# A change to a kernel

A Trainium2 kernel in raw Bass. Each change is traced through the code before it is run; then its result is given, and at the end why.

## The inputs

From the reference program:

~~~python
kernel_name = 'mk_adj_preln_d2_adj_r2_a67a7a'
_drawn_inputs = setup_inputs
def setup_inputs(seed: int=0):
    np.random.seed(seed)
    _w = jnp.asarray
    def _rec_inputs():
        import jax
        import jax.numpy as jnp
        _gk = jax.random.key(seed)
        x = -0.0005207 + 1.001 * jax.random.normal(jax.random.fold_in(_gk, 1), (4096, 128), jnp.float32)
        _a = jax.random.bernoulli(jax.random.fold_in(_gk, 2), 0.00390625, (4096, 4096))
        adj = _a.astype(jnp.int32)
        return (x, adj)
    x, adj = _rec_inputs()
    def _L0_gnn_setup():
        import jax, jax.numpy as jnp
        import numpy as np
        NEG_INF = -9000000000000000.0
        key = jax.random.key(seed)
        k1, k2, k3, k4 = jax.random.split(key, 4)
        N, F_IN, F_OUT = (4096, 128, 128)
        x = jax.random.normal(k1, (N, F_IN), dtype=jnp.float32)
        adj = jax.random.randint(k2, (N, N), 0, 2, dtype=jnp.int32)
        W = jax.random.normal(k3, (F_OUT, F_IN), dtype=jnp.float32) * (1.0 / np.sqrt(F_IN))
        a = jax.random.normal(k4, (2 * F_OUT,), dtype=jnp.float32) * (1.0 / np.sqrt(2 * F_OUT))
        return {'x': x, 'adj': adj, 'W': W, 'a': a}
    _L0_gnn_all = _L0_gnn_setup()
    _L0_gnn_in = {k: v for k, v in _L0_gnn_all.items() if k in ('W', 'a')}
    del _L0_gnn_all
    def _L1_gnn_setup():
        import jax, jax.numpy as jnp
        import numpy as np
        N = 4096
        IN_FEATS = 128
        OUT_FEATS = 128
        key = jax.random.key(seed)
        k_adj, k_x, k_att, k_w = jax.random.split(key, 4)
        adjacency = jax.random.randint(k_adj, (N, N), 0, 2, dtype=jnp.int32)
        inputs = jax.random.normal(k_x, (N, IN_FEATS), dtype=jnp.float32)
        attention_projection = jax.random.normal(k_att, (N, N), dtype=jnp.float32)
        W = jax.random.normal(k_w, (IN_FEATS, OUT_FEATS), dtype=jnp.float32) / np.sqrt(IN_FEATS)
        b = jnp.zeros((OUT_FEATS,), dtype=jnp.float32)
        return {'adjacency': adjacency, 'inputs': inputs, 'attention_projection': attention_projection, 'W': W, 'b': b}
    _L1_gnn_all = _L1_gnn_setup()
    _L1_gnn_in = {k: v for k, v in _L1_gnn_all.items() if k in ('W', 'b')}
    del _L1_gnn_all
    return {'x': x, 'adj': adj, 'L0_gnn_W': _L0_gnn_in['W'], 'L0_gnn_a': _L0_gnn_in['a'], 'L1_gnn_W': _L1_gnn_in['W'], 'L1_gnn_b': _L1_gnn_in['b']}
def setup_inputs(seed=0):
    import zlib
    import numpy as np
    out = dict(_drawn_inputs(seed))
    spreads = {'L1_gnn_b': (0.0, 0.553)}
    factors = {}
    for name, (base, spread) in spreads.items():
        noise = np.random.default_rng([zlib.crc32(name.encode()), seed]).standard_normal(out[name].shape)
        drawn = base * np.exp(spread * noise) if base else spread * noise
        out[name] = jnp.asarray(drawn.astype(out[name].dtype))
    for name, factor in factors.items():
        out[name] = (out[name] * factor).astype(out[name].dtype)
    return out
~~~

## The kernel

This version passes the check below. Parts that the changes do not touch are left out, as marked.

~~~python
from contextlib import ExitStack
import concourse.bass as bass
from concourse import mybir
ALU = mybir.AluOpType
ACT = mybir.ActivationFunctionType
F32 = mybir.dt.float32
F16 = mybir.dt.float16
F8 = mybir.dt.float8e4
U8 = mybir.dt.uint8
U32 = mybir.dt.uint32
I32 = mybir.dt.int32
AX_X = mybir.AxisListType.X
P = 128
N = 4096
F = 128
NJ = N // P
IG = 512
NG = N // IG
NB = IG // P
CJ = 4
NCH = NJ // CJ
HJ = 2
RAW = 4
CH = CJ * IG
SLOTS = 5
SPILL = NG - SLOTS
ONE = 0x38
SC = 4096.0
EPS = 1e-5
W = F + 1
XQ = 4
QB = NJ // XQ
HF = 4
NT = 4
SI_CHUNK = 3
KACT0, KACT = 2, 1
BIG = 2.0 ** 120
def ds(start, size):
    return bass.ds(start, size)
def wait_next(eng, sem, level, step):
    eng.wait_ge(sem, level)
    eng.reg_add(level, level, step)
def gat_sum_kernel(nc, x_in, adj_in, w0_in, w0t_in, a_in, w1_in, b1_in, out, spill, s_dram):
    with ExitStack() as ctx:
        def sb(name, shape, dt):
            return ctx.enter_context(nc.sbuf_tensor(name, shape, dt))
        def ps(name):
            return ctx.enter_context(nc.psum_tensor(name, [P, 512], F32))
        def sem(name):
            return ctx.enter_context(nc.semaphore(name))
        M = sb("M", [P, SLOTS * NJ * IG], U8)
        raw = sb("raw", [P, RAW * HJ * IG], I32)
        key = sb("key", [P, 2 * CH], U8)
        pos = sb("pos", [P, 2 * CH], U8)
        neg = sb("neg", [P, 2 * CH], U8)
        s_row = sb("s_row", [P, N], F32)
        s_now = sb("s_now", [P, IG], F32)
        XAB = sb("XAB", [P, 2 * NJ * 2 * W], F16)
        XA = XAB[:, 0:NJ * 2 * W].rearrange("p (j k w) -> p j k w", k=2, w=W)
        XB = XAB[:, NJ * 2 * W:].rearrange("p (j k w) -> p j k w", k=2, w=W)
        h2 = sb("h2", [P, NJ * 2 * F], F16)
        x = sb("x", [P, NJ * F], F32)
        ident = sb("ident", [P, P], F32)
        ones = sb("ones", [P, P], F32)
        w0 = sb("w0", [P, F], F32)
        w0t = sb("w0t", [P, F], F32)
# ... lines 67 to 82 left out
        S = sb("S", [P, 1], F32)
# ... lines 84 to 87 left out
        Es = sb("Es", [P, 2 * NJ], F32)
        lone = sb("lone", [P, W], F32)
# ... lines 90 to 106 left out
        acc = [ps(f"acc{b}") for b in range(NB)]
        aux = [ps(f"aux{b}") for b in range(4)]
# ... lines 109 to 112 left out
        raw_here = [sem(f"raw_here{b}") for b in range(RAW)]
        slot_free = sem("slot_free")
        mask_made = sem("mask_made")
# ... lines 116 to 119 left out
        consts = sem("consts")
# ... lines 121 to 140 left out
        row_here = sem("row_here")
# ... lines 142 to 154 left out
        lone_summed = sem("lone_summed")
        lone_made = sem("lone_made")
# ... lines 157 to 168 left out
        block_summed = sem("block_summed")
        xab_made = sem("xab_made")
        u_high = sem("u_high")
# ... lines 172 to 186 left out
        EPI = 3
# ... lines 188 to 190 left out
        def back_of(g):
            w = NJ * IG
            if g < 2:
                return XAB[:, :].bitcast(U8)[:, g * w:(g + 1) * w]
            return s_row[:, :].bitcast(U8)
        block = ctx.enter_context(nc.Block())
        @block.sync
        def _(sp):
# ... lines 199 to 201 left out
            def load(g, h):
                b = h % RAW
                sp.dma_start(raw[:, b * HJ * IG:(b + 1) * HJ * IG],
                             adj_in[ds(g * P, P), h * HJ * IG:(h + 1) * HJ * IG]).then_inc(raw_here[b], 16)
            for h in range(RAW):
                load(0, h)
# ... lines 208 to 210 left out
            for h in range(RAW, 2 * NCH):
                sp.wait_ge(mask_made, h - RAW + 1)
                load(0, h)
            with sp.Fori(1, NG) as g:
                for h in range(2 * NCH):
                    sp.wait_ge(mask_made, g * 2 * NCH + (h - RAW + 1))
                    load(g, h)
            for g in range(NG):
# ... lines 219 to 224 left out
        def _(pool):
            p = nc.gpsimd
            p.memset(half[:, :], -0.5).then_inc(consts, 1)
            p.memset(ones[:, :], 1.0).then_inc(consts, 1)
            p.memset(lone[:, F:W], float(N)).then_inc(consts, 1)
            p.memset(ident[:, :], 0.0).then_inc(consts, 1)
            pool.wait_ge(consts, 4)
            p.affine_select(out=ident[:, :], in_=ident[:, :], compare_op=ALU.not_equal, fill=1.0,
                            base=0, pattern=[[-1, P]], channel_multiplier=1).then_inc(ident_made, 1)
            p.memset(freed[:, 0:1], 0.0).then_inc(slot_free, SLOTS)
            def x_deviations(q):
                r = slice(q * QB, (q + 1) * QB)
                pool.wait_ge(x_stats, q + 1)
                p.tensor_scalar(ve[:, r], mv3[:, r, 1], EPS, 1.0, ALU.add, ALU.mult).then_inc(pool_pro, 1)
                pool.wait_ge(pool_pro, q + 1)
                p.tensor_tensor(rs[:, r], ve[:, r], half[:, :], ALU.pow).then_inc(x_devs, 1)
            def four(t, c):
                return t[:, c * IG:(c + 1) * IG].rearrange("p (b f) -> p b f", f=F)
            def spread(t, o):
                return t[:, o:o + NB].unsqueeze(2).to_broadcast([P, NB, F])
            def sum_hn(c):
                pool.wait_ge(hc_made, c + 1)
                if c == 0:
                    p.tensor_tensor(four(hsum, 0), four(hc, 0), spread(rs, 0), ALU.mult).then_inc(hsum_made, 1)
                    return
                pool.wait_ge(hsum_made, c)
                p.tensor_tensor(four(hn4, 0), four(hc, c), spread(rs, c * NB), ALU.mult).then_inc(hn4_made, 1)
                pool.wait_ge(hn4_made, c)
                p.tensor_tensor(hsum, hsum, hn4, ALU.add).then_inc(hsum_made, 1)
            def scaled_f(m):
                c, k = divmod(m, 2)
                if m >= HF:
                    pool.wait_ge(xab_made, m - HF + 1)
                p.tensor_tensor(four(hf, m % HF), four(hc, c), spread(Gs, k * NJ + c * NB),
                                ALU.mult).then_inc(hf_made, 1)
# ... lines 260 to 277 left out
            def spill_group(g):
                w = NJ * IG
                pool.wait_ge(mask_made, (g + 1) * 2 * NCH)
                pool.dma_start(spill[:, g * w:(g + 1) * w], M[:, g * w:(g + 1) * w]).then_inc(spilled, 16)
            def deviations(g):
                pool.wait_ge(var_made, g + 1)
                p.tensor_scalar(gve[:, :], gmv3[:, :, 1], EPS, 1.0, ALU.add, ALU.mult).then_inc(pool_epi, 1)
                p.tensor_scalar(gnm[:, :], gmv3[:, :, 0], -SC, 0.0, ALU.mult, ALU.add).then_inc(devs_made, 1)
                pool.wait_ge(pool_epi, g + 1)
                p.tensor_tensor(grs[:, :], gve[:, :], half[:, 0:NB], ALU.pow).then_inc(devs_made, 1)
# ... lines 288 to 290 left out
            pool.wait_ge(spilled, 16 * SPILL)
            pool.wait_ge(neg_made, SPILL * NCH)
            p.memset(freed[:, 1:2], 0.0).then_inc(slot_free, SPILL)
            for g in range(SPILL, NG - 1):
                deviations(g)
            pool.wait_ge(block_summed, NG * NCH * NB)
            for g in range(SPILL):
                w = NJ * IG
# ... lines 299 to 301 left out
        def _(act):
# ... lines 303 to 305 left out
            act.wait_ge(wa_summed, 1)
            a(wa[:, :], aux[3][:, 0:2 * F + 2], ACT.Copy).then_inc(wa_made, 1)
            for q in range(XQ):
                act.wait_ge(nm_made, q + 1)
                for j in range(q * QB, (q + 1) * QB):
                    ins = a(hc[:, j * F:(j + 1) * F], x[:, j * F:(j + 1) * F], ACT.Relu, bias=nm[:, j:j + 1])
                    if j % NB == NB - 1:
                        ins.then_inc(hc_made, 1)
                if q == 0:
                    act.wait_ge(ht_turned, 1)
                    a(hT[:, 0:IG], acc[0][:, :], ACT.Copy).then_inc(ht_by_act, 1)
                if q == 1:
                    act.wait_ge(si_turned, 1)
                    a(s_turned[0:NB, :], aux[0][0:NB, 0:P], ACT.Copy).then_inc(s_turned_made, 1)
            def row_for_keys(g):
                act.wait_ge(act_keys, g * NCH)
                a(s_now[:, :], s_row[:, ds(g * IG, IG)], ACT.Copy).then_inc(row_now, 1)
            def keys_free(g, c, t):
                if c == 0:
                    act.wait_ge(row_now, g + 1)
                if not (isinstance(t, int) and t < 2):
                    act.wait_ge(neg_made, t - 1)
            def keys(c, n=KACT):
                o = (c % 2) * CH
                for k in range(n):
                    j = c * CJ + k
                    last = a(key[:, o + k * IG:o + (k + 1) * IG].bitcast(F8), s_now[:, :], ACT.Relu,
                             bias=bsj[:, j:j + 1], scale=BIG, saturate=False)
                last.then_inc(act_keys, 1)
            def masks(g, c):
                for k in range(2):
                    h = 2 * c + k
                    b = h % RAW
                    act.wait_ge(raw_here[b], 16 * (g * (2 * NCH // RAW) + h // RAW + 1))
                    a(M[:, ds((g % SLOTS) * (NJ * IG) + h * HJ * IG, HJ * IG)],
                      raw[:, b * HJ * IG:(b + 1) * HJ * IG],
                      ACT.Copy, scale=float(ONE)).then_inc(mask_made, 1)
            def high_parts(g):
                for b in range(NB):
                    act.wait_ge(block_summed, g * (NCH * NB) + ((NCH - 1) * NB + b + 1))
                    a(u[:, b * W:(b + 1) * W], acc[b][:, 0:W], ACT.Copy,
                      scale=Es[:, ds(g * NB + b, 1)]).then_inc(u_high, 1)
            def turned(g):
                act.wait_ge(u_turned, g + 1)
                a(uT[:, :], aux[2][:, :], ACT.Copy).then_inc(ut_here, 1)
            def centred(g):
                act.wait_ge(devs_made, 2 * g + 2)
                for b in range(NB):
                    last = a(tt[:, b * F:(b + 1) * F], x[:, ds(g * IG + b * F, F)], ACT.Relu,
                             bias=gnm[:, b:b + 1], scale=SC)
                last.then_inc(act_scaled, 1)
                act.wait_ge(act_scaled, g + 1)
                for b in range(NB):
                    last = a(h2[:, ds(g * 2 * IG + 2 * b * F, F)], tt[:, b * F:(b + 1) * F], ACT.Copy,
                             scale=grs[:, b:b + 1])
                last.then_inc(act_high, 1)
            def high_of_f(m):
                c, k = divmod(m, 2)
                if m == 0:
                    act.wait_ge(hf_first, 1)
                else:
                    act.wait_ge(hf_made, m)
                a((XA, XB)[k][:, c * NB:(c + 1) * NB, 0, 0:F],
                  hf[:, (m % HF) * IG:(m % HF + 1) * IG].rearrange("p (b f) -> p b f", f=F),
                  ACT.Copy).then_inc(xab_high, 1)
            act.wait_ge(row_summed, 1)
            a(s_row[:, 0:IG], aux[0][:, :], ACT.Copy).then_inc(row_made, 1)
            a(s_now[:, :], aux[0][:, :], ACT.Copy).then_inc(row_now, 1)
            masks(0, 0)
            act.wait_ge(sj_made, 2)
            keys_free(0, 0, 0)
            keys(0, KACT0)
            act.wait_ge(less_max, 1)
            a(Fs[:, 0:NJ], et[:, 0:NJ], ACT.Exp).then_inc(f_made, 1)
            a(Fs[:, NJ:], et[:, 0:NJ], ACT.Exp, scale=0.2).then_inc(f_made, 1)
            for c in range(NCH):
                high_of_f(2 * c)
                high_of_f(2 * c + 1)
                if c == 0:
                    masks(0, 1)
                if c + 1 < NCH:
                    keys_free(0, c + 1, c + 1)
                    keys(c + 1, KACT0)
                if c + 2 < NCH:
                    masks(0, c + 2)
                if c == SI_CHUNK:
                    act.wait_ge(si_turned, 2)
                    a(s_turned[:, :], aux[0][0:NJ, 0:P], ACT.Copy).then_inc(s_turned_made, 1)
                    act.wait_ge(s_turned_made, 2)
                    act.dma_start(s_dram.rearrange("(j p) -> j p", p=P), s_turned[:, :]).then_inc(row_sent, 16)
                if c == SI_CHUNK + 1:
                    act.wait_ge(e_args, 1)
                    a(Es[:, :], et[:, NJ:3 * NJ], ACT.Exp).then_inc(e_made, 1)
                    act.wait_ge(row_sent, 16)
                    act.dma_start(s_row[:, IG:], s_dram[IG:].partition_broadcast(P)).then_inc(row_here, 16)
            act.wait_ge(row_here, 16)
            act.wait_ge(e_made, 1)
            with act.Fori(1, NG) as g:
                act.wait_ge(slot_free, g + 1)
                row_for_keys(g)
                for c in range(NCH):
                    keys_free(g, c, g * NCH + c)
                    masks(g, c)
                    keys(c)
                    if c == 1:
                        high_parts(g - 1)
                    if c == 3:
                        turned(g - 1)
                    if c == 7:
                        centred(g - 1)
            high_parts(NG - 1)
            turned(NG - 1)
            centred(NG - 1)
            for n in range(NG):
                act.wait_ge(agg_summed, n + 1)
                if n >= 1:
                    act.wait_ge(y_made, n)
                a(uT[:, :], aux[n % 2][:, :], ACT.Copy, scale=1.0 / SC).then_inc(agg_here, 1)
        @block.vector
        def _(dve):
# ... lines 426 to 431 left out
            def step(ins):
                n[0] += 1
                ins.then_inc(dve_pro, 1)
            def settle():
                dve.wait_ge(dve_pro, n[0])
# ... lines 437 to 439 left out
            def statistics(q):
                r = slice(q * QB, (q + 1) * QB)
                dve.wait_ge(x_here[q], 16)
                for j in range(q * QB, (q + 1) * QB):
                    last = v.bn_stats(st[:, j * 6:(j + 1) * 6], x[:, j * F:(j + 1) * F])
                last.then_inc(stats_made, 1)
                dve.wait_ge(stats_made, q + 1)
                for j in range(q * QB, (q + 1) * QB):
                    last = v.bn_aggr(mv[:, 2 * j:2 * j + 2], st[:, j * 6:(j + 1) * 6])
                last.then_inc(x_stats, 1)
                dve.wait_ge(x_stats, q + 1)
                v.tensor_scalar(nm[:, r], mv3[:, r, 0], -1.0, None, ALU.mult).then_inc(nm_made, 1)
            sums = [0]
            def scores(k, j0, j1):
                if sums[0]:
                    dve.wait_ge(scores_made, sums[0])
                sums[0] += 1
                for j in range(j0, j1):
                    last = v.tensor_tensor_reduce(
                        out=products[:, j % QB * F:(j % QB + 1) * F], in0=hc[:, j * F:(j + 1) * F],
                        in1=wa[:, k * F:(k + 1) * F], scale=1.0, scalar=0.0, op0=ALU.mult, op1=ALU.add,
                        accum_out=s_raw[:, k * NJ + j:k * NJ + j + 1])
                last.then_inc(scores_made, 1)
            def turned_x(g):
                dve.wait_ge(ht_turned, g + 1)
                v.tensor_copy(hT[:, g * IG:(g + 1) * IG], acc[g][:, :]).then_inc(ht_by_dve, 1)
            cols = aux[1][:, 0:2 * NT * NB].rearrange("p (j k) -> p j k", k=2)
            sj = s_cols[:, NJ:2 * NJ]
# ... lines 468 to 478 left out
            dve.wait_ge(wa_made, 1)
            dve.wait_ge(hc_made, early // NB + 2)
            scores(1, early, early + QB)
            for g in range(NT + 2, NG):
                dve.wait_ge(hc_made, g + 1)
                scores(1, g * NB, (g + 1) * NB)
            dve.wait_ge(cols_summed, NT)
            dve.wait_ge(x_devs, XQ)
            step(v.tensor_tensor(sj[:, 0:early], cols[:, :, 1], rs[:, 0:early], ALU.mult))
            dve.wait_ge(scores_made, sums[0])
            step(v.tensor_tensor(sj[:, early:], s_raw[:, NJ + early:2 * NJ], rs[:, early:], ALU.mult))
            settle()
            step(v.reduce_max(smx[:, :], sj, AX_X))
# ... lines 492 to 494 left out
            v.tensor_scalar(nsj[:, :], sj, -1.0, None, ALU.mult).then_inc(sj_made, 1)
            def keys(g, c, t, n=KACT):
                o = (c % 2) * CH
                for k in range(n, CJ):
                    j = c * CJ + k
                    last = v.tensor_scalar(key[:, o + k * IG:o + (k + 1) * IG], s_row[:, ds(g * IG, IG)],
                                           nsj[:, j:j + 1], float(ONE), ALU.is_gt, ALU.mult)
                last.then_inc(keys_made, 1)
            def low_of_f(m):
                c, k = divmod(m, 2)
                X = (XA, XB)[k]
                dve.wait_ge(xab_high, m + 1)
                v.tensor_tensor(X[:, c * NB:(c + 1) * NB, 1, 0:F],
                                hf[:, (m % HF) * IG:(m % HF + 1) * IG].rearrange("p (b f) -> p b f", f=F),
                                X[:, c * NB:(c + 1) * NB, 0, 0:F], ALU.subtract).then_inc(xab_made, 1)
            def split(g, c, t):
                o = (c % 2) * CH
                m = M[:, ds((g % SLOTS) * (NJ * IG) + c * CH, CH)].bitcast(U32)
                dve.wait_ge(mask_made, t * 2 + 2)
                dve.wait_ge(act_keys, t + 1)
                if not (isinstance(t, int) and t < 2):
                    dve.wait_ge(block_summed, (t - 1) * NB)
                dve.wait_ge(keys_made, t + 1)
                v.tensor_tensor(pos[:, o:o + CH].bitcast(U32), m, key[:, o:o + CH].bitcast(U32),
                                ALU.bitwise_and).then_inc(pos_made, 1)
                dve.wait_ge(pos_made, t + 1)
                v.tensor_tensor(neg[:, o:o + CH].bitcast(U32), m, pos[:, o:o + CH].bitcast(U32),
                                ALU.bitwise_xor).then_inc(neg_made, 1)
            def gather(g):
                for b in range(NB):
                    dve.wait_ge(u_high, g * NB + b + 1)
                    ub = u[:, b * W:(b + 1) * W]
                    v.scalar_tensor_tensor(ub, acc[b][:, W:2 * W], Es[:, ds(g * NB + b, 1)], ub,
                                           ALU.mult, ALU.add).then_inc(u_low, 1)
                    dve.wait_ge(u_low, g * NB + b + 1)
                    v.scalar_tensor_tensor(ub, acc[b][:, 2 * W:3 * W], Es[:, ds(g * NB + (NJ + b), 1)], ub,
                                           ALU.mult, ALU.add).then_inc(u_made, 1)
            def complete(g):
                uw = u[:, :].rearrange("p (b w) -> p b w", w=W)
                dve.wait_ge(u_made, g * NB + NB)
                v.tensor_scalar(z[:, :], uw[:, :, F], 0.0, None, ALU.is_equal).then_inc(dve_epi, 1)
                dve.wait_ge(dve_epi, g * EPI + 1)
                for b in range(NB):
                    ub = u[:, b * W:(b + 1) * W]
                    last = v.scalar_tensor_tensor(ub, lone[:, :], z[:, b:b + 1], ub, ALU.mult, ALU.add)
                last.then_inc(u_whole, 1)
                dve.wait_ge(u_whole, g + 1)
                v.reciprocal(rv[:, :], uw[:, :, F]).then_inc(dve_epi, 1)
            def residual(g):
                dve.wait_ge(att_made, g + 1)
                dve.wait_ge(dve_epi, g * EPI + 2)
                for b in range(NB):
                    xb = x[:, ds(g * IG + b * F, F)]
                    last = v.scalar_tensor_tensor(xb, aux[3][:, b * F:(b + 1) * F], rv[:, b:b + 1], xb,
                                                  ALU.mult, ALU.add)
                last.then_inc(x1_made, 1)
                if isinstance(g, int):
                    dve.wait_ge(x1_made, g + 1)
                else:
                    wait_next(dve, x1_made, x1_due, 1)
                for b in range(NB):
                    last = v.bn_stats(gst[:, b * 6:(b + 1) * 6], x[:, ds(g * IG + b * F, F)])
                last.then_inc(dve_epi, 1)
                if isinstance(g, int):
                    dve.wait_ge(dve_epi, g * EPI + 3)
                else:
                    wait_next(dve, dve_epi, stats_due, EPI)
                for b in range(NB):
                    last = v.bn_aggr(gmv[:, 2 * b:2 * b + 2], gst[:, b * 6:(b + 1) * 6])
                last.then_inc(var_made, 1)
            def low_normal(g):
                dve.wait_ge(act_high, g + 1)
                for b in range(NB):
                    last = v.scalar_tensor_tensor(h2[:, ds(g * 2 * IG + (2 * b + 1) * F, F)],
                                                  tt[:, b * F:(b + 1) * F], grs[:, b:b + 1],
                                                  h2[:, ds(g * 2 * IG + 2 * b * F, F)],
                                                  ALU.mult, ALU.subtract)
                last.then_inc(h2_made, 1)
            dve.wait_ge(row_made, 1)
            dve.wait_ge(sj_made, 2)
            keys(0, 0, 0, KACT0)
            dve.wait_ge(smax_spread, 1)
            step(v.reduce_max(S[:, :], aux[2][:, 0:P], AX_X))
            settle()
            v.tensor_scalar(et[:, 0:NJ], sj, S[:, 0:1], None, ALU.subtract).then_inc(less_max, 1)
            dve.wait_ge(rsc_made, 1)
            dve.wait_ge(f_made, 2)
            v.tensor_tensor(Gs[:, :].rearrange("p (k j) -> p k j", k=2), Fs[:, :].rearrange("p (k j) -> p k j", k=2),
                            rsc[:, :].unsqueeze(1).to_broadcast([P, 2, NJ]), ALU.mult).then_inc(g_made, 1)
            dve.wait_ge(g_made, 1)
            v.tensor_tensor(hf[:, 0:IG].rearrange("p (b f) -> p b f", f=F),
                            hc[:, 0:IG].rearrange("p (b f) -> p b f", f=F),
                            Gs[:, 0:NB].unsqueeze(2).to_broadcast([P, NB, F]), ALU.mult).then_inc(hf_first, 1)
            split(0, 0, 0)
            for k, X in enumerate((XA, XB)):
                fk = Fs[:, k * NJ:(k + 1) * NJ]
                v.tensor_scalar(X[:, :, 0, F], fk, SC, None, ALU.mult).then_inc(f_cols, 1)
            for k, X in enumerate((XA, XB)):
                fk = Fs[:, k * NJ:(k + 1) * NJ]
                dve.wait_ge(f_cols, 1 + k)
                v.scalar_tensor_tensor(X[:, :, 1, F], fk, SC, X[:, :, 0, F], ALU.mult,
                                       ALU.subtract).then_inc(f_cols, 1)
            for c in range(NCH):
                low_of_f(2 * c)
                low_of_f(2 * c + 1)
                if c + 1 < NCH:
                    keys(0, c + 1, c + 1, KACT0)
                    split(0, c + 1, c + 1)
                if c == 0:
                    scores(0, early, early + QB)
                if c == 1:
                    scores(0, early + QB, NJ)
                    v.tensor_tensor(s_cols[:, NB:early], cols[:, NB:, 0], rs[:, NB:early], ALU.mult).then_inc(si_made, 1)
                    dve.wait_ge(scores_made, sums[0])
                    v.tensor_tensor(s_cols[:, early:NJ], s_raw[:, early:NJ], rs[:, early:NJ],
                                    ALU.mult).then_inc(si_made, 1)
                    dve.wait_ge(si_made, 3)
                    step(v.tensor_scalar(et[:, NJ:2 * NJ], s_cols[:, 0:NJ], S[:, 0:1], None, ALU.add))
                    settle()
                    step(v.scalar_tensor_tensor(tt[:, 0:NJ], et[:, NJ:2 * NJ], 0.2, et[:, NJ:2 * NJ],
                                                ALU.mult, ALU.max))
                    settle()
                    step(v.scalar_tensor_tensor(et[:, 2 * NJ:], et[:, NJ:2 * NJ], 0.2, tt[:, 0:NJ],
                                                ALU.mult, ALU.subtract))
                    settle()
                    v.tensor_tensor(et[:, NJ:2 * NJ], et[:, NJ:2 * NJ], tt[:, 0:NJ],
                                    ALU.subtract).then_inc(e_args, 1)
                if c == 7:
                    dve.wait_ge(lone_summed, 1)
                    v.tensor_copy(lone[:, 0:F], aux[1][:, P:2 * P]).then_inc(lone_made, 1)
            dve.wait_ge(row_here, 16)
            with dve.Fori(1, NG) as g:
                keys(g, 0, g * NCH)
                for c in range(NCH):
                    t = g * NCH + c
                    if c + 1 < NCH:
                        keys(g, c + 1, t + 1)
                    split(g, c, t)
                    if c == 0:
                        gather(g - 1)
                    if c == 1:
                        complete(g - 1)
                    if c == 5:
                        residual(g - 1)
                low_normal(g - 1)
            gather(NG - 1)
            complete(NG - 1)
            residual(NG - 1)
            low_normal(NG - 1)
            dve.wait_ge(w_here, 48)
            for n in range(NG):
                i = (n + SPILL) % NG
                dve.wait_ge(y_made, n + 1)
                if n >= 1:
                    dve.wait_ge(o_made, n * NB)
                for b in range(NB):
                    v.tensor_tensor(tt[:, b * F:(b + 1) * F], acc[n % 2][:, b * F:(b + 1) * F], b1[:, :],
                                    ALU.add).then_inc(y_used, 1)
                for b in range(NB):
                    dve.wait_ge(y_used, n * NB + b + 1)
                    xb = x[:, i * IG + b * F:i * IG + (b + 1) * F]
                    v.scalar_tensor_tensor(xb, tt[:, b * F:(b + 1) * F], 0.0, xb, ALU.max,
                                           ALU.add).then_inc(o_made, 1)
        @block.tensor
        def _(pe):
            mm = nc.tensor.matmul
            chunks_due = pe.alloc_register("chunks_due")
            pe.reg_mov(chunks_due, NCH + 1)
            banks_due = pe.alloc_register("banks_due")
            pe.reg_mov(banks_due, 1)
            pe.wait_ge(a_spread, 2)
            pe.wait_ge(w0_here, 16)
            for k in range(2):
                last = mm(aux[3][:, k * F:(k + 1) * F], uT[:, k * F:(k + 1) * F], w0[:, :], start=True, stop=True,
                          skip_group_check=True)
            mm(aux[3][:, 2 * F:2 * F + 2], w0[:, :], a2[:, :], start=True, stop=True,
               skip_group_check=True).then_inc(wa_summed, 1)
            def turn_x(g):
                pe.wait_ge(hc_made, g + 1)
                for b in range(NB):
                    j = g * NB + b
                    last = nc.tensor.transpose(acc[g][:, b * P:(b + 1) * P], hc[:, j * F:(j + 1) * F], ident[:, :])
                last.then_inc(ht_turned, 1)
            def cols(g):
                for b in range(NB):
                    j = g * NB + b
                    last = mm(aux[1][:, 2 * j:2 * j + 2], hT[:, j * P:(j + 1) * P], wa[:, 2 * F:2 * F + 2],
                              start=True, stop=True, skip_group_check=True)
                last.then_inc(cols_summed, 1)
            pe.wait_ge(ident_made, 1)
# ... lines 685 to 690 left out
            pe.wait_ge(si_made, 1)
            nc.tensor.transpose(aux[0][0:NB, 0:P], s_cols[:, 0:NB], ident[:, :]).then_inc(si_turned, 1)
            turn_x(3)
            pe.wait_ge(ht_by_dve, 1)
            cols(1)
            pe.wait_ge(s_turned_made, 1)
            for b in range(NB):
                last = mm(aux[0][:, b * P:(b + 1) * P], ident[0:NB, b:b + 1].to_broadcast([NB, P]),
                          s_turned[0:NB, :], start=True, stop=True, skip_group_check=True)
            last.then_inc(row_summed, 1)
            for g in range(2, NT):
                pe.wait_ge(ht_by_dve, g)
                cols(g)
            pe.wait_ge(smax_made, 1)
            mm(aux[2][:, 0:P], ones[:, :], tt[:, 0:P], start=True, stop=True,
               skip_group_check=True).then_inc(smax_spread, 1)
            pe.wait_ge(f_cols, 4)
            def chunk(g, c, t):
                o = (c % 2) * CH
                if isinstance(t, int):
                    pe.wait_ge(neg_made, t + 1)
                else:
                    wait_next(pe, neg_made, chunks_due, 1)
                if isinstance(t, int):
                    pe.wait_ge(xab_made, 2 * c + 2)
                for b in range(NB):
                    if c == 0:
                        if not isinstance(t, int):
                            wait_next(pe, u_made, banks_due, 1)
                    for k in range(CJ):
                        j = c * CJ + k
                        first, end = j == 0, j == NJ - 1
                        q = o + k * IG + b * P
                        dp = pos[:, q:q + P].bitcast(F8)
                        dn = neg[:, q:q + P].bitcast(F8)
                        mm(acc[b][:, 0:2 * W], dp, XA[:, j, :, :].rearrange("p k w -> p (k w)"),
                           start=first, stop=end, skip_group_check=True)
                        mm(acc[b][:, 2 * W:3 * W], dn, XB[:, j, 0, :], start=False, stop=False,
                           skip_group_check=True)
                        last = mm(acc[b][:, 2 * W:3 * W], dn, XB[:, j, 1, :], start=False, stop=end,
                                  skip_group_check=True)
                    last.then_inc(block_summed, 1)
            def turn(g):
                pe.wait_ge(u_whole, g + 1)
                for b in range(NB):
                    last = nc.tensor.transpose(aux[2][:, b * P:(b + 1) * P], u[:, b * W:b * W + F], ident[:, :])
                last.then_inc(u_turned, 1)
            def project(g):
                pe.wait_ge(ut_here, g + 1)
                for b in range(NB):
                    last = mm(aux[3][:, b * F:(b + 1) * F], uT[:, b * P:(b + 1) * P], w0t[:, :],
                              start=True, stop=True, skip_group_check=True)
                last.then_inc(att_made, 1)
            for c in range(NCH):
                chunk(0, c, c)
                if c == 6:
                    pe.wait_ge(hsum_made, NG)
                    for b in range(NB):
                        last = mm(aux[1][:, P:2 * P], ones[:, :], hsum[:, b * F:(b + 1) * F], start=(b == 0),
                                  stop=(b == NB - 1), skip_group_check=True)
                    last.then_inc(lone_summed, 1)
                if c == SI_CHUNK - 1:
                    pe.wait_ge(si_made, 3)
                    pe.wait_ge(row_now, 1)
                    nc.tensor.transpose(aux[0][0:NJ, 0:P], s_cols[:, 0:NJ], ident[:, :]).then_inc(si_turned, 1)
            pe.wait_ge(w_here, 48)
            with pe.Fori(1, NG) as g:
                for c in range(NCH):
                    chunk(g, c, g * NCH + c)
                    if c == 1:
                        turn(g - 1)
                    if c == 3:
                        project(g - 1)
            def project_y(n):
                pe.wait_ge(agg_here, n + 1)
                if n >= 2:
                    pe.wait_ge(o_made, (n - 1) * NB)
                for b in range(NB):
                    last = mm(acc[n % 2][:, b * F:(b + 1) * F], uT[:, b * P:(b + 1) * P], w1[:, :],
                              start=True, stop=True, skip_group_check=True)
                last.then_inc(y_made, 1)
            for n in range(NG):
# ... lines 773 to 777 left out
                for j in range(NJ):
                    if n == 0 and j % NB == 0:
                        pe.wait_ge(h2_made, j // NB + 1)
                    src = back_of(i) if i < SPILL else M[:, (i % SLOTS) * NJ * IG:(i % SLOTS + 1) * NJ * IG]
                    for k in range(2):
                        last = mm(aux[n % 2][:, :], h2[:, (2 * j + k) * F:(2 * j + k + 1) * F],
                                  src[:, j * IG:(j + 1) * IG].bitcast(F8),
                                  start=(j == 0 and k == 0), stop=(j == NJ - 1 and k == 1))
                    if n == 0 and j == 7:
                        turn(NG - 1)
                    if n == 0 and j == 15:
                        project(NG - 1)
                    if j == 3 and n >= 1:
                        project_y(n - 1)
                last.then_inc(agg_summed, 1)
            project_y(NG - 1)
def kernel(x, adj, L0_gnn_W, L0_gnn_a, L1_gnn_W, L1_gnn_b):
# ... lines 795 to 797 left out
    def flat(a):
        return np.ascontiguousarray(a)
# ... lines 800 to 810 left out
    args = [nc.dram_tensor(k, t.shape, mybir.dt.from_np(t.dtype), kind="ExternalInput").ap()
            for k, t in arrays.items()]
    out = nc.dram_tensor("out_dram", (P, NJ * F), F32, kind="ExternalOutput").ap()
    spill = nc.dram_tensor("spill_dram", (P, SPILL * NJ * IG), U8, kind="Internal").ap()
    s_dram = nc.dram_tensor("s_dram", (N,), F32, kind="Internal").ap()
# ... lines 816 to 820 left out
~~~

## The check

Each version is built for the chip and then run in the instruction-level simulator with its race detector on. The run must end, and the outputs must be finite and agree with the reference within bounds. A version can fail by a data race, a semaphore race, a deadlock, NaN or inf, wrong values, a read of memory that it has not written, or a refusal by the build. The simulator fills memory that was never written with NaN and refuses most reads of bytes that still belong to an earlier tile.

## Change 1, to the kernel above

~~~diff
--- before.py
+++ after.py
@@ -32,11 +32,14 @@
 QB = NJ // XQ
 HF = 4
 NT = 4
-SI_CHUNK = 3
-KACT0, KACT = 2, 1
+SI_CHUNK = 4
+KACT = 1
+WARM = 24
 BIG = 2.0 ** 120
 def ds(start, size):
     return bass.ds(start, size)
+def keys0(c):
+    return KACT + 1 if c < NT else KACT
 def wait_next(eng, sem, level, step):
     eng.wait_ge(sem, level)
     eng.reg_add(level, level, step)
@@ -332,19 +335,19 @@
                     last = a(key[:, o + k * IG:o + (k + 1) * IG].bitcast(F8), s_now[:, :], ACT.Relu,
                              bias=bsj[:, j:j + 1], scale=BIG, saturate=False)
                 last.then_inc(act_keys, 1)
+            def mask(g, h):
+                b = h % RAW
+                act.wait_ge(raw_here[b], 16 * (g * (2 * NCH // RAW) + h // RAW + 1))
+                a(M[:, ds((g % SLOTS) * (NJ * IG) + h * HJ * IG, HJ * IG)],
+                  raw[:, b * HJ * IG:(b + 1) * HJ * IG],
+                  ACT.Copy, scale=float(ONE)).then_inc(mask_made, 1)
             def masks(g, c):
                 for k in range(2):
-                    h = 2 * c + k
-                    b = h % RAW
-                    act.wait_ge(raw_here[b], 16 * (g * (2 * NCH // RAW) + h // RAW + 1))
-                    a(M[:, ds((g % SLOTS) * (NJ * IG) + h * HJ * IG, HJ * IG)],
-                      raw[:, b * HJ * IG:(b + 1) * HJ * IG],
-                      ACT.Copy, scale=float(ONE)).then_inc(mask_made, 1)
-            def high_parts(g):
-                for b in range(NB):
-                    act.wait_ge(block_summed, g * (NCH * NB) + ((NCH - 1) * NB + b + 1))
-                    a(u[:, b * W:(b + 1) * W], acc[b][:, 0:W], ACT.Copy,
-                      scale=Es[:, ds(g * NB + b, 1)]).then_inc(u_high, 1)
+                    mask(g, 2 * c + k)
+            def high_part(g, b):
+                act.wait_ge(block_summed, g * (NCH * NB) + ((NCH - 1) * NB + b + 1))
+                a(u[:, b * W:(b + 1) * W], acc[b][:, 0:W], ACT.Copy,
+                  scale=Es[:, ds(g * NB + b, 1)]).then_inc(u_high, 1)
             def turned(g):
                 act.wait_ge(u_turned, g + 1)
                 a(uT[:, :], aux[2][:, :], ACT.Copy).then_inc(ut_here, 1)
@@ -372,20 +375,21 @@
             a(s_row[:, 0:IG], aux[0][:, :], ACT.Copy).then_inc(row_made, 1)
             a(s_now[:, :], aux[0][:, :], ACT.Copy).then_inc(row_now, 1)
             masks(0, 0)
+            mask(0, 2)
             act.wait_ge(sj_made, 2)
             keys_free(0, 0, 0)
-            keys(0, KACT0)
+            keys(0, keys0(0))
             act.wait_ge(less_max, 1)
             a(Fs[:, 0:NJ], et[:, 0:NJ], ACT.Exp).then_inc(f_made, 1)
             a(Fs[:, NJ:], et[:, 0:NJ], ACT.Exp, scale=0.2).then_inc(f_made, 1)
-            for c in range(NCH):
-                high_of_f(2 * c)
-                high_of_f(2 * c + 1)
-                if c == 0:
-                    masks(0, 1)
-                if c + 1 < NCH:
-                    keys_free(0, c + 1, c + 1)
-                    keys(c + 1, KACT0)
+            mask(0, 3)
+            high_of_f(0)
+            high_of_f(1)
+            for c in range(NCH - 1):
+                high_of_f(2 * c + 2)
+                high_of_f(2 * c + 3)
+                keys_free(0, c + 1, c + 1)
+                keys(c + 1, keys0(c + 1))
                 if c + 2 < NCH:
                     masks(0, c + 2)
                 if c == SI_CHUNK:
@@ -400,20 +404,36 @@
                     act.dma_start(s_row[:, IG:], s_dram[IG:].partition_broadcast(P)).then_inc(row_here, 16)
             act.wait_ge(row_here, 16)
             act.wait_ge(e_made, 1)
-            with act.Fori(1, NG) as g:
+            def next_group(g):
                 act.wait_ge(slot_free, g + 1)
                 row_for_keys(g)
-                for c in range(NCH):
+                keys_free(g, 0, g * NCH)
+                masks(g, 0)
+                keys(0)
+            def group(g):
+                high_part(g - 1, 0)
+                keys_free(g, 1, g * NCH + 1)
+                mask(g, 2)
+                high_part(g - 1, 1)
+                mask(g, 3)
+                high_part(g - 1, 2)
+                high_part(g - 1, 3)
+                keys(1)
+                for c in range(2, NCH):
                     keys_free(g, c, g * NCH + c)
                     masks(g, c)
                     keys(c)
-                    if c == 1:
-                        high_parts(g - 1)
-                    if c == 3:
+                    if c == 4:
                         turned(g - 1)
-                    if c == 7:
+                    if c == 6:
                         centred(g - 1)
-            high_parts(NG - 1)
+            next_group(1)
+            with act.Fori(1, NG - 1) as g:
+                group(g)
+                next_group(g + 1)
+            group(NG - 1)
+            for b in range(NB):
+                high_part(NG - 1, b)
             turned(NG - 1)
             centred(NG - 1)
             for n in range(NG):
@@ -507,7 +527,7 @@
                 v.tensor_tensor(X[:, c * NB:(c + 1) * NB, 1, 0:F],
                                 hf[:, (m % HF) * IG:(m % HF + 1) * IG].rearrange("p (b f) -> p b f", f=F),
                                 X[:, c * NB:(c + 1) * NB, 0, 0:F], ALU.subtract).then_inc(xab_made, 1)
-            def split(g, c, t):
+            def split_pos(g, c, t):
                 o = (c % 2) * CH
                 m = M[:, ds((g % SLOTS) * (NJ * IG) + c * CH, CH)].bitcast(U32)
                 dve.wait_ge(mask_made, t * 2 + 2)
@@ -517,15 +537,23 @@
                 dve.wait_ge(keys_made, t + 1)
                 v.tensor_tensor(pos[:, o:o + CH].bitcast(U32), m, key[:, o:o + CH].bitcast(U32),
                                 ALU.bitwise_and).then_inc(pos_made, 1)
+            def split_neg(g, c, t):
+                o = (c % 2) * CH
+                m = M[:, ds((g % SLOTS) * (NJ * IG) + c * CH, CH)].bitcast(U32)
                 dve.wait_ge(pos_made, t + 1)
                 v.tensor_tensor(neg[:, o:o + CH].bitcast(U32), m, pos[:, o:o + CH].bitcast(U32),
                                 ALU.bitwise_xor).then_inc(neg_made, 1)
-            def gather(g):
-                for b in range(NB):
+            def split(g, c, t):
+                split_pos(g, c, t)
+                split_neg(g, c, t)
+            def gather(g, blocks):
+                for b in blocks:
+                    ub = u[:, b * W:(b + 1) * W]
                     dve.wait_ge(u_high, g * NB + b + 1)
-                    ub = u[:, b * W:(b + 1) * W]
                     v.scalar_tensor_tensor(ub, acc[b][:, W:2 * W], Es[:, ds(g * NB + b, 1)], ub,
                                            ALU.mult, ALU.add).then_inc(u_low, 1)
+                for b in blocks:
+                    ub = u[:, b * W:(b + 1) * W]
                     dve.wait_ge(u_low, g * NB + b + 1)
                     v.scalar_tensor_tensor(ub, acc[b][:, 2 * W:3 * W], Es[:, ds(g * NB + (NJ + b), 1)], ub,
                                            ALU.mult, ALU.add).then_inc(u_made, 1)
@@ -572,7 +600,7 @@
                 last.then_inc(h2_made, 1)
             dve.wait_ge(row_made, 1)
             dve.wait_ge(sj_made, 2)
-            keys(0, 0, 0, KACT0)
+            keys(0, 0, 0, keys0(0))
             dve.wait_ge(smax_spread, 1)
             step(v.reduce_max(S[:, :], aux[2][:, 0:P], AX_X))
             settle()
@@ -594,16 +622,17 @@
                 dve.wait_ge(f_cols, 1 + k)
                 v.scalar_tensor_tensor(X[:, :, 1, F], fk, SC, X[:, :, 0, F], ALU.mult,
                                        ALU.subtract).then_inc(f_cols, 1)
-            for c in range(NCH):
-                low_of_f(2 * c)
-                low_of_f(2 * c + 1)
-                if c + 1 < NCH:
-                    keys(0, c + 1, c + 1, KACT0)
-                    split(0, c + 1, c + 1)
-                if c == 0:
-                    scores(0, early, early + QB)
-                if c == 1:
-                    scores(0, early + QB, NJ)
+            low_of_f(0)
+            low_of_f(1)
+            for c in range(NCH - 1):
+                keys(0, c + 1, c + 1, keys0(c + 1))
+                low_of_f(2 * c + 2)
+                split_pos(0, c + 1, c + 1)
+                low_of_f(2 * c + 3)
+                split_neg(0, c + 1, c + 1)
+                if early + c * NB < NJ:
+                    scores(0, early + c * NB, early + (c + 1) * NB)
+                if early + (c + 1) * NB == NJ:
                     v.tensor_tensor(s_cols[:, NB:early], cols[:, NB:, 0], rs[:, NB:early], ALU.mult).then_inc(si_made, 1)
                     dve.wait_ge(scores_made, sums[0])
                     v.tensor_tensor(s_cols[:, early:NJ], s_raw[:, early:NJ], rs[:, early:NJ],
@@ -619,25 +648,33 @@
                     settle()
                     v.tensor_tensor(et[:, NJ:2 * NJ], et[:, NJ:2 * NJ], tt[:, 0:NJ],
                                     ALU.subtract).then_inc(e_args, 1)
-                if c == 7:
-                    dve.wait_ge(lone_summed, 1)
-                    v.tensor_copy(lone[:, 0:F], aux[1][:, P:2 * P]).then_inc(lone_made, 1)
-            dve.wait_ge(row_here, 16)
-            with dve.Fori(1, NG) as g:
-                keys(g, 0, g * NCH)
-                for c in range(NCH):
-                    t = g * NCH + c
-                    if c + 1 < NCH:
-                        keys(g, c + 1, t + 1)
-                    split(g, c, t)
-                    if c == 0:
-                        gather(g - 1)
-                    if c == 1:
-                        complete(g - 1)
-                    if c == 5:
+            keys(1, 0, NCH)
+            dve.wait_ge(lone_summed, 1)
+            v.tensor_copy(lone[:, 0:F], aux[1][:, P:2 * P]).then_inc(lone_made, 1)
+            def group(g):
+                t = g * NCH
+                split(g, 0, t)
+                gather(g - 1, [0])
+                keys(g, 1, t + 1)
+                gather(g - 1, [1, 2])
+                gather(g - 1, [3])
+                split(g, 1, t + 1)
+                complete(g - 1)
+                for c in range(2, NCH):
+                    keys(g, c, t + c)
+                    if c == 7 and not isinstance(g, int):
+                        keys(g + 1, 0, t + NCH)
+                    split(g, c, t + c)
+                    if c == 4:
                         residual(g - 1)
-                low_normal(g - 1)
-            gather(NG - 1)
+                    if c == 6:
+                        low_normal(g - 1)
+            with dve.Fori(1, NG - 1) as g:
+                group(g)
+            group(NG - 1)
+            gather(NG - 1, [0])
+            gather(NG - 1, [1, 2])
+            gather(NG - 1, [3])
             complete(NG - 1)
             residual(NG - 1)
             low_normal(NG - 1)
@@ -662,6 +699,11 @@
             pe.reg_mov(chunks_due, NCH + 1)
             banks_due = pe.alloc_register("banks_due")
             pe.reg_mov(banks_due, 1)
+            def warm(n):
+                for _ in range(n):
+                    mm(aux[3][:, P:2 * P], ones[:, :], ones[:, :], start=True, stop=True, skip_group_check=True)
+            pe.wait_ge(consts, 4)
+            warm(WARM)
             pe.wait_ge(a_spread, 2)
             pe.wait_ge(w0_here, 16)
             for k in range(2):
@@ -704,6 +746,7 @@
             pe.wait_ge(smax_made, 1)
             mm(aux[2][:, 0:P], ones[:, :], tt[:, 0:P], start=True, stop=True,
                skip_group_check=True).then_inc(smax_spread, 1)
+            warm(WARM)
             pe.wait_ge(f_cols, 4)
             def chunk(g, c, t):
                 o = (c % 2) * CH
@@ -749,7 +792,7 @@
                         last = mm(aux[1][:, P:2 * P], ones[:, :], hsum[:, b * F:(b + 1) * F], start=(b == 0),
                                   stop=(b == NB - 1), skip_group_check=True)
                     last.then_inc(lone_summed, 1)
-                if c == SI_CHUNK - 1:
+                if c == SI_CHUNK:
                     pe.wait_ge(si_made, 3)
                     pe.wait_ge(row_now, 1)
                     nc.tensor.transpose(aux[0][0:NJ, 0:P], s_cols[:, 0:NJ], ident[:, :]).then_inc(si_turned, 1)
@@ -759,7 +802,7 @@
                     chunk(g, c, g * NCH + c)
                     if c == 1:
                         turn(g - 1)
-                    if c == 3:
+                    if c == 2:
                         project(g - 1)
             def project_y(n):
                 pe.wait_ge(agg_here, n + 1)
~~~

### Trace

1. The diff, in order.
   - Constants: `SI_CHUNK` 3→4, `KACT0` replaced by `keys0(c)` (2 for c<4, else 1), `WARM = 24`.
   - ACT: `masks` divided into `mask`; `high_parts` into `high_part(g, b)`. Touches M, raw, u, acc, `mask_made`, `u_high`.
   - ACT prologue: masks 2 and 3 earlier, `high_of_f` one chunk ahead, loop to `NCH - 1`.
   - ACT main loop rotated: `next_group` (s_now, key half 0, masks) at the tail of `group`, last group peeled.
   - DVE: `split` in two parts, `gather` by block lists; prologue interleaved anew; scores spread over c=0..3; `keys(1, 0, NCH)` hoisted; the lone copy moved; main loop rotated and peeled; `dve.wait_ge(row_here, 16)` removed.
   - PE: `warm` on aux[3][:, 128:256] twice, the s_cols transpose at chunk 4, `project` after chunk 2.

2. Key shares. ACT calls `keys(c + 1, keys0(c + 1))` and DVE `keys(0, c + 1, c + 1, keys0(c + 1))`. For c=0 both split at k=2; for chunk 4 both at k=1. In later groups both use KACT=1. Every quarter of key has exactly one writer.

3. Mask order. ACT issues h=0,1,2, then 3, then 4,5 at c=0, up to 14,15 at c=5; then 0,1 of group 1 in `next_group(1)`, then 2,3, 4.. in `group`. `mask_made` therefore still counts h in order, which the loads on SP need (`g * 2 * NCH + (h - RAW + 1)`). Waits on raw_here keep their values.

4. Can the prologue deadlock? DVE c=0: `low_of_f(2)` wants xab_high 3, so ACT needs hf_made 2; `scaled_f(2)` has no xab wait since 2<HF. `split_pos(0,1,1)` wants mask_made 4 and act_keys 2; both are issued by ACT without any wait on neg. DVE c=1: `low_of_f(4)` needs `scaled_f(4)`, which waits xab_made 1, already reached. `split_pos(0,2,2)` wants block_summed 4, chunk 0, which wants neg_made 1 and xab_made 2. At c=6: `low_of_f(14)` needs xab_made 11, with 14 done; `split_pos(0,7,7)` wants block_summed 24, chunks 0..5, needing neg_made 6 and xab_made 12. No cycle. The pool call order of `scaled_f` is left out.

5. Scores. The value of `early` is left out, but `range(NT + 2, NG)` after two quarters' scores from `early` fits NT*NB = 16. Then c=0..3 cover j=16..31 by fours, and c=3 meets `early + (c + 1) * NB == NJ`, giving si_made 3 and e_args. Each call waits the previous scores_made, so products is not overwritten early. PE waits si_made 3 after chunk 4; chunk 4 needs neg_made 5 and xab_made 10, both from DVE's c=3. ACT's c=4 waits si_turned 2 and sends the row, c=5 issues its load into s_row. This closes without a cycle.

6. Warm matmuls. `pe.wait_ge(consts, 4)` covers ones. The first burst precedes the PE matmuls that write aux[3][:, 128:256], same queue, and MATMULs complete in program order. The second follows smax_made; DVE had waited `wa_made` before the scores behind that maximum, so ACT's read of aux[3] is over. No reader overlaps on that bank.

7. The hoisted keys. `keys(1, 0, NCH)` reads `s_row[:, ds(g * IG, IG)]` with g=1, which is columns 512..1023. Who writes them? Ahead of this read only `act.dma_start(s_row[:, IG:], s_dram[IG:].partition_broadcast(P)).then_inc(row_here, 16)`, issued at ACT's c=5. The removed `dve.wait_ge(row_here, 16)` was DVE's wait for it. In the new text, after the DVE `for c in range(NCH - 1)` loop comes `keys(1, 0, NCH)` at once; `lone_summed` is waited only after it.

8. Does another semaphore order it indirectly? The last DVE waits before it are in split 7: mask_made 16, act_keys 8, block_summed 24, keys_made 8, pos_made 8. act_keys 8 comes from ACT's c=6, after the DMA was issued at c=5, but ACT's own `act.wait_ge(row_here, 16)` stands after its loop. So act_keys 8 proves issue only. The Trainium skill's DMA page says that only the completion semaphore at its full increment shows that all data has landed. block_summed is PE, which never waits row_here; xab_high and mask_made come from ACT before that wait. The first indirect order is act_keys 9 in `split(1, 0, 8)`, issued after `keys(1, 0, 8)`.

9. So DVE's three tensor_scalar reads for k=1..3 of chunk 8 and the DMA write of columns 512.. are unordered. The DMA carries 128 × 3584 × 4 bytes, about 1.8 MB, several microseconds, against roughly one ACT chunk of work and the last split on DVE; an overlap is plausible also in time. If the read came first it would meet unwritten bytes too, but the unordered pair holds under any timing.

10. Later `keys`: `keys(1, 1, 9)` follows split(1,0,8), whose wait on act_keys 9 comes after ACT's row_here wait. Only the hoisted call is exposed. Its key-half WAR closes: `split_neg` 6 had waited pos_made 7, and ACT's part of half 0 waits neg_made 7.

11. Main loop, middle trip g=4, t=32. ACT `next_group(5)` waits slot_free 6 and pool needs spilled 48 and neg_made 24, reached long before; deviations(2) depends on residual(2) in group 3. ACT's `high_part(3, b)` waits block_summed 128+; DVE gathers after u_high; u_made rises 1, then 2, 3, then 4, matching banks_due. PE's `project` after chunk 2 waits ut_here from ACT c=4, whose keys_free wants neg_made 35, chunk 2's split, needing block_summed 132, chunk (4,0). That closes. DVE's split (4,4) needs chunks through (4,2), issued ahead of project. Low_normal at c=6 waits act_high from ACT c=6, whose devs_made comes from residual at c=4.

12. Last trip: `group(7)` skips the extra keys as g is an int; the Fori at g=6 made keys(7, 0). Residual(6) then waits literal 7 and 21 for x1_made and dve_epi, consistent counts. Reuse of u and tt stays ordered through u_turned and devs_made.

13. Weighing: the single fault found is the lost row_here wait before `keys(1, 0, NCH)`. It is unordered on every schedule, and a race detector should report it as a DMA write against a VectorE read of s_row. Wrong values or unwritten reads would only be timing-dependent consequences. Forecast: a data race.

Verdict before the run: it fails with a data race (chance of passing: 4 in 100).

### Result

The version read memory that it had not written, or went out of bounds.

~~~text
RuntimeError: Attempt to read data for sbuf tensor s_row (id: 11) accessed memory that's uninitialized
~~~

## Trying a fix

Steps 7 to 9 found this fault: the uninitialized `s_row` in the message is columns 512 to 1023, read by `keys(1, 0, NCH)` before the broadcast load lands. The removed `dve.wait_ge(row_here, 16)` must stand before that hoisted call.

~~~diff
--- before.py
+++ after.py
@@ -649,4 +649,5 @@
                     v.tensor_tensor(et[:, NJ:2 * NJ], et[:, NJ:2 * NJ], tt[:, 0:NJ],
                                     ALU.subtract).then_inc(e_args, 1)
+            dve.wait_ge(row_here, 16)
             keys(1, 0, NCH)
             dve.wait_ge(lone_summed, 1)
~~~

The count of 16 is the load's full completion, so the hoisted read and every later `keys` read of `s_row` follow the write. ACT sends the row after chunk 4's scores and needs nothing that DVE issues behind this wait, so no cycle appears. The rotated loops keep their counts on recounting. What remains is a fault that the early stop hid in the main loop or in left-out lines. Chance of passing: 87 in 100.

The patched version passed the check.

The run confirms that the wait was the fault in this check; the patched version was not run on a chip. The patch cures it and keeps the change. It also puts the lone copy behind the wait, which that copy does not need. In "the uninitialized `s_row` in the message is columns 512 to 1023", the columns come from the code, since the message names the tensor alone. The try's "after chunk 4's scores" should name PE's chunk 4: the last `scores` call is DVE's at c = 3, the transpose of `s_cols` follows PE's chunk 4, and ACT issues the load of `s_row` at c = 5.

## Why change 1 failed

The rule is that a DMA's data is shown to have landed by the full increment of 16 on its semaphore, as the Trainium skill's DMA page says. Before the change, DVE's wait on `row_here` stood ahead of its first read past column 511. A chip would be harmed: the comparison could use stale SBUF bytes and give wrong keys for three of chunk 8's four quarters (not run).

The trace in hindsight. Steps 7 to 9 reached the cause. The error is in how step 13 ranked the symptoms. Step 9 noted that a read that came first "would meet unwritten bytes", then step 13 called that only a timing-dependent consequence and forecast a race report, without checking which failure would come first.

The printed code leans the other way. These columns have no earlier writer in the printed lines, and the message fits that, so any early read meets never-written memory, which the check treats as a failure of its own. The DMA is issued after ACT's c = 5 keys, and carries 128 × 3584 × 4 = 1,835,008 bytes; at the skill's 436 GB/s port ceiling that is over 4 µs, plus a fixed cost of about 2 µs. Between it and DVE's read stands little more than the last chunk's work.

Three smaller statements are wrong, without effect on the verdict. Step 5 speaks of "two quarters' scores from `early`"; the printed call `scores(1, early, early + QB)` covers one quarter, which is two groups of NB, and that is what fits `range(NT + 2, NG)` with `early` at 16. Step 8 calls `act_keys` 9 the first indirect order, but `split(1, 0, 8)` waits on `mask_made` 18 before it, and ACT makes that mask after its own `row_here` wait too. Step 11 says that `high_part(3, b)` waits for `block_summed` 128 and more; the levels are 3 × 32 + 28 + b + 1, so 125 to 128.

To carry over. When a change moves a read ahead of the wait for the DMA that fills its operand, or removes that wait, look for another wait that orders the two. If there is none and that DMA is the first writer of those bytes, the fault can show as a read of unwritten memory, not as a race.
